# A change to a kernel

A Trainium2 kernel in raw Bass. Each change is traced through the code before it is run; then its result is given, and at the end why.

## The inputs

The reference program's inputs, by name, type and shape:

~~~text
x: float32 [32, 128, 128]
cond_1024: float32 [32, 128]
ctx_1024: float32 [32, 77, 128]
L0_xcond_W_mod: float32 [128, 768]
L0_xcond_b_mod: float32 [768]
L0_xcond_W_qkv: float32 [128, 384]
L0_xcond_b_qkv: float32 [384]
L0_xcond_W_proj: float32 [128, 128]
L0_xcond_b_proj: float32 [128]
L0_xcond_W_qc: float32 [128, 128]
L0_xcond_b_qc: float32 [128]
L0_xcond_W_kvc: float32 [128, 256]
L0_xcond_b_kvc: float32 [256]
L0_xcond_W_cproj: float32 [128, 128]
L0_xcond_b_cproj: float32 [128]
L0_xcond_W_mlp1: float32 [128, 512]
L0_xcond_b_mlp1: float32 [512]
L0_xcond_W_mlp2: float32 [512, 128]
L0_xcond_b_mlp2: float32 [128]
~~~

## The kernel

This version passes the check below. Parts that the changes do not touch are left out, as marked.

~~~python
from contextlib import ExitStack
import concourse.bass as bass
from concourse import mybir
B, T, C = 32, 128, 128
H, D = 16, 8
S = 77
F = 512
G = 2
NPAIR = B // G
GT, GS = G * T, G * S
NF = F // 128
MG = 4
NGRP = B // MG
NU = 4
# ... lines 15 to 19 left out
HALF = 64
# ... lines 21 to 39 left out
MISC = [("max_c1", "back3", 0), ("proj_c", "back4", 1),
# ... lines 41 to 48 left out
class Pair:
# ... lines 50 to 54 left out
    def exists(self):
        return not isinstance(self.n, int) or 0 <= self.n < NPAIR
    def first(self, m=1):
        return isinstance(self.n, int) and self.n < m
    def shift(self, d):
        return Pair(self.i, self.k + d)
class Slot:
    def __init__(self, i, k):
        here = Pair(i, k)
        self.pairs = {"far": here.shift(2), "ahead": here.shift(1), "here": here,
# ... lines 65 to 72 left out
    def last(self, n=0):
        return isinstance(self.i, int) and 2 * self.i + self.k == LAST_SLOT - n
    def before(self):
        return Slot(self.i, self.k - 1)
    def use_before(self, uses, stream, u):
        at = next(n for n, (name, _, unit) in enumerate(uses) if (name, unit) == (stream, u))
        slot = self
        for _ in range(3 * len(uses)):
            at -= 1
            if at < 0:
                slot, at = slot.before(), at + len(uses)
            name, whose, unit = uses[at]
            if slot.pairs[whose].exists():
                return name, slot.pairs[whose], unit
        return None
    def job_before(self, name):
        names = [m[0] for m in MISC]
        slot, at = self, names.index(name)
        for _ in range(4 * len(MISC)):
            at -= 1
            if at < 0:
                slot, at = slot.before(), len(MISC) - 1
            job, whose, bank = MISC[at]
            if bank == BANK[name] and slot.pairs[whose].exists():
                return job, slot.pairs[whose]
# ... lines 98 to 106 stand in the diff
    for s in range(2 * LOOP[1], LAST_SLOT + 1):
        emit(Slot(s // 2, s % 2))
def block_kernel(nc, x, cond, ctx, w_mod, b_mod, w_qkv, b_qkv, w_proj, b_proj, w_qc, b_qc, w_kvc, b_kvc,
                 w_cproj, b_cproj, w_mlp1, b_mlp1, w_mlp2, b_mlp2, out):
# ... lines 111 to 113 left out
    with es:
# ... lines 115 to 118 left out
        sems = {}
# ... lines 120 to 123 left out
        ctx_sb = sb("ctx_sb", [S, B, C])
        cond_sb = sb("cond_sb", [B, C])
        wmod_sb = sb("wmod_sb", [C, 6 * C])
        wqkv_sb = sb("wqkv_sb", [C, 3 * C])
        wproj_sb = sb("wproj_sb", [C, C])
        wqc_sb = sb("wqc_sb", [C, C])
        wkvc_sb = sb("wkvc_sb", [C, 2 * C])
        wcproj_sb = sb("wcproj_sb", [C, C])
        w1_sb = sb("w1_sb", [C, F])
        w2_sb = sb("w2_sb", [128, NF, C])
        wdh = sb("wdh", [C, 4, C])
        bmod_sb = sb("bmod_sb", [C, 6])
        bdh = sb("bdh", [C, 4])
        bv_sb = sb("bv_sb", [C, 2])
        bo_sb = sb("bo_sb", [C, 3])
        b1_sb = sb("b1_sb", [128, NF])
        bo2 = sb("bo2", [C, 2])
        ident = sb("ident", [128, 128])
        ident16 = sb("ident16", [128, 128], bf16)
# ... lines 143 to 145 left out
        mod = sb("mod", [C, 6, B])
        gb_a = sb("gb_a", [C, B])
# ... lines 148 to 152 left out
        v_m = pairbuf("v_m", [T, G, H, 32])
        vc_m = pairbuf("vc_m", [T, G, H, 32])
# ... lines 155 to 163 left out
        qkcp = sb("qkcp", [C, 2, 3, GT], bf16)
# ... lines 165 to 178 left out
        for kind in ("s", "c"):
            att[kind] = dict(sum=sb(f"{kind}_sum", [128, G, 2, T]),
                             rden=sb(f"{kind}_rden", [T, 2 * G, 8]),
                             o=sb(f"{kind}_o", [T, 2 * G, 8, D]))
        oT = sb("oT", [C, GT])
        ocT = sb("ocT", [C, GT])
        gate_bc = sb("gate_bc", [128, B, C])
        gb_bc = sb("gb_bc", [128, B, C])
        wg = sb("wg", [C, G, C])
        bc3 = sb("bc3", [C, 3], bf16)
        bcr = sb("bcr", [C, 1])
        bc_rows = sb("bc_rows", [128, C], bf16)
# ... lines 191 to 197 left out
        hT = [t[:].rearrange("p h a t -> p (h a t)").bitcast(f32)[:, 0:NF * MG * T].rearrange(
            "p (k t) -> p k t", k=NF) for t in qk_st]
        m_y = pairbuf("m_y", [C, MG * T])
        m_out = pairbuf("m_out", [T, MG, C])
        wide = [es.enter_context(nc.psum_tensor(f"wide{i}", [128, 2, 512], f32)) for i in range(2)]
        ps_max, ps_st = wide
        ps_o = es.enter_context(nc.psum_tensor("ps_o", [128, 512], f32))
# ... lines 205 to 211 stand in the diff
                     "smax_ps smaxc_ps st_ps stc_ps pv_ps pvc_ps ot_ps obt_ps oct_ps obct_ps "
                     "xmT_set qk0_set v_set cT_set kvc0_set x1T_set qc0_set exp_set expc_set "
                     "sum_set sumc_set oT_set ocT_set "
                     "qch_set kch_set gbc_ps gbc_set wg_set xb_set qkr_set kcr_set qcr_set mx_set mxc_set nmh_set nm_set nmch_set nmc_set nmT_set "
# ... lines 216 to 226 left out
        def w(eng, name, value):
            eng.wait_ge(sems[name], value)
        def hold(eng, name, value):
            eng.wait_ge(sems[name], value)
            eng.sem_inc(sems[f"held_{eng.engine.name}"], 1)
# ... lines 232 to 240 left out
        def batch(p, b):
            return bass.ds(2 * p.n + b, 1) if not isinstance(p.n, int) else slice(2 * p.n + b, 2 * p.n + b + 1)
        def batches(p):
            return bass.ds(2 * p.n, G) if not isinstance(p.n, int) else slice(2 * p.n, 2 * p.n + G)
        def column(tile, p, b):
            return tile[:, batch(p, b)]
        def bass_view(vt, keys):
            return bass.AP(vt, 0, [[G * H * 32, keys], [64, G * NM], [32 + 2 * D, 2], [1, D]])
        key_parts = [qkcp[:, 1, n].rearrange("c (b k) -> c b k", b=G)[:, :, 0:S] for n in range(3)]
        u32 = mybir.dt.uint32
# ... lines 251 to 258 stand in the diff
                             x[n * q4:(n + 1) * q4].rearrange("b t c -> t b c")).then_inc(sems[f"x_in{n}"], 16)
                sp.dma_start(ctx_sb[:, n * q4:(n + 1) * q4],
                             ctx[n * q4:(n + 1) * q4].rearrange("b t c -> t b c")).then_inc(sems[f"c_in{n}"], 16)
# ... lines 262 to 290 stand in the diff
                        sp.dma_start(dst[c:128:ROWSTEP], parts[:].rearrange("c a p t -> c (a p) t")[:, a:b + 4:b + 3 - a]
                                     ).then_inc(sems[name], 16)
            def max_rows(dst, b, src, name):
                for r in range(2):
                    sp.dma_start(dst[KROWS + r:128:HALF, :, 0, b * T:(b + 1) * T],
                                 src[r * H:(r + 1) * H, b]).then_inc(sems[name], 16)
            def slot(s):
                a, h, f, e = (s.pair(n) for n in ("ahead", "here", "back2", "back3"))
                if f:
                    if f.first(2):
                        w(sp, "zq_set", 4)
                        w(sp, "zk_set", 4)
                    hold(sp, "kc2_set", f.n + 1)
                    hold(sp, "qch_set", f.n + 1)
                    if not f.first(2):
                        w(sp, "stc_ps", 2 * NU * (f.n - 1))
                    stack(qkc_st[f.par], qkcp, f"qkc_in{f.par}", 0)
                if e:
                    w(sp, "nmcT_set", 2 * e.n + 2)
                    max_rows(qkc_st[e.par], 1, nmcT, f"mc_in{e.par}1")
                if f:
                    w(sp, "qc1_set", f.n + 1)
                    stack(qkc_st[f.par], qkcp, f"qkc_in{f.par}", 1)
                    w(sp, "qc2_set", f.n + 1)
                    stack(qkc_st[f.par], qkcp, f"qkc_in{f.par}", 2)
                if h:
                    w(sp, "nmT_set", 2 * h.n + 1)
                    max_rows(qk_st[h.par], 0, nmT, f"m_in{h.par}0")
                if a:
                    if a.first(2):
                        w(sp, "zq_set", a.n + 1)
                        w(sp, "zk_set", a.n + 1)
                    hold(sp, "qk0_set", a.n + 1)
                    if not a.first(2):
                        w(sp, "st_ps", 2 * NU * (a.n - 1))
                    stack(qk_st[a.par], qkp, f"qk_in{a.par}", 0)
                if h:
                    w(sp, "nmT_set", 2 * h.n + 2)
                    max_rows(qk_st[h.par], 1, nmT, f"m_in{h.par}1")
                if a:
                    w(sp, "qk1_set", a.n + 1)
                    stack(qk_st[a.par], qkp, f"qk_in{a.par}", 1)
                    w(sp, "qk2_set", a.n + 1)
                    stack(qk_st[a.par], qkp, f"qk_in{a.par}", 2)
# ... lines 335 to 341 stand in the diff
                at = bass.ds(g, 1) if not isinstance(g, int) else slice(g, g + 1)
                dst = out.rearrange("(g b) t c -> g t b c", b=MG)[at].rearrange("o t b c -> t (o b) c")
                sp.dma_start(dst, src).then_inc(sems[f"out{par}"], 16)
            with sp.Fori(0, NGRP // 2) as i:
                store(2 * i, 0)
                store(2 * i + 1, 1)
            w(sp, "out0", 16 * (NGRP // 2))
            w(sp, "out1", 16 * (NGRP // 2))
        @block.gpsimd
        def _(pool):
            nc.gpsimd.memset(ident[:], 0.0).then_inc(sems["z_pool"], 1)
            pool.wait_ge(sems["z_pool"], 1)
            nc.gpsimd.affine_select(out=ident[:], in_=ident[:], compare_op=ALU.not_equal, fill=1.0, base=0,
                                    pattern=[[-1, 128]], channel_multiplier=1).then_inc(sems["z_pool"], 1)
            pool.wait_ge(sems["z_pool"], 2)
            nc.gpsimd.tensor_copy(ident16[:], ident[:]).then_inc(sems["id_set"], 1)
            nc.gpsimd.memset(eps_sb[:], EPS).then_inc(sems["z_pool"], 1)
            nc.gpsimd.memset(mhalf[:], -0.5).then_inc(sems["z_pool"], 1)
            pool.wait_ge(sems["z_pool"], 4)
            def rstd(kind, p):
                L = ln[kind]
                w(pool, f"{kind}_mv_set", p.n + 1)
                nc.gpsimd.tensor_tensor(L["ve"][:], L["mv"][:, :, 1], eps_sb[0:L["rows"], 0:G],
                                        ALU.add).then_inc(sems[f"{kind}_ve_set"], 1)
# ... lines 366 to 374 left out
            def parts(p, whole, dst, rest, ready, name, loaded):
# ... lines 376 to 378 left out
                elif name == "kc":
                    w(pool, "pad_set", 1)
# ... lines 381 to 386 left out
            def split_max(p, b, mxt, nmt, counted, high, both, taken):
                if not p.first():
                    w(pool, taken, 2 * p.n + b - 1)
                hold(pool, counted, NU * p.n + 2 * b + 2)
# ... lines 391 to 393 left out
            def m_rstd_step(g):
                w(pool, "m_mv_set", g + 1)
                nc.gpsimd.tensor_tensor(m_ve[:], m_mv[:, :, 1], eps_sb[:, 0:MG], ALU.add).then_inc(sems["m_ve_set"], 1)
                w(pool, "m_ve_set", g + 1)
# ... lines 398 to 406 stand in the diff
                nc.gpsimd.tensor_tensor(xs[:, batches(p)], xs[:, batches(p)], gb_bc[:, batches(p)],
                                        ALU.add).then_inc(sems["xb_set"], 1)
            def slot(s):
                far, a, h, d, f = (s.pair(n) for n in ("far", "ahead", "here", "back1", "back2"))
                if f:
                    parts(f, qcx[:], [qkcp[:, 0, n] for n in range(3)], qcr[:], "qc0_set", "qc", "qkc_in")
# ... lines 413 to 431 left out
                if far:
                    rstd("x", far)
# ... lines 434 to 438 left out
                if far:
                    if far.first():
                        pool.wait_ge(sems["wq_in"], 16 * 3)
                        for n, (src, at) in enumerate(((wqkv_sb, 0), (wqkv_sb, C), (wqc_sb, 0), (wkvc_sb, 0))):
                            for s_ in range(2):
                                last = nc.gpsimd.tensor_copy(
                                    wdh[:, n, HALF * s_:HALF * (s_ + 1)].rearrange("c (d m) -> c d m", d=D),
                                    src[:, at:at + C].rearrange("c (m s d) -> c s d m", s=2, d=D)[:, s_])
                            last.then_inc(sems["wdh_set"], 1)
                        for par in range(2):
                            nc.gpsimd.memset(qk_st[par][:, :, 1].bitcast(u32), 0x3F803F80).then_inc(sems["zk_set"], 1)
                        for par in range(2):
                            nc.gpsimd.memset(qkc_st[par][:, :, 1].bitcast(u32), 0).then_inc(sems["z_pool"], 1)
                        pool.wait_ge(sems["z_pool"], 6)
                        for par in range(2):
                            nc.gpsimd.memset(qkc_st[par][:, :, 1].rearrange("c m (b k) -> c m b k", b=G)[:, :, :, 0:S],
                                             1.0).then_inc(sems["zk_set"], 1)
            slots(pool, slot)
# ... lines 457 to 459 left out
        def _(dve):
            for st in qk_st + qkc_st:
                nc.vector.memset(st[:, :, 0].bitcast(u32), 0).then_inc(sems["zq_set"], 1)
            dve.wait_ge(sems["cond_t"], 1)
            nc.vector.tensor_copy(condT[:], ps_max[:, 0, 0:B]).then_inc(sems["condT_set"], 1)
            dve.wait_ge(sems["tanh_set"], 1)
            nc.vector.tensor_scalar(tanh_c[:], tanh_c[:], 0.5, 0.5, ALU.mult, ALU.add).then_inc(sems["sig_set"], 1)
            dve.wait_ge(sems["sig_set"], 1)
            nc.vector.tensor_tensor(siluT[:], tanh_c[:], condT[:], ALU.mult).then_inc(sems["silu_set"], 1)
            def tables():
                dve.wait_ge(sems["mod_ps"], 1)
                dve.wait_ge(sems["bm_in"], 16)
                for k in range(6):
                    last = nc.vector.tensor_scalar(mod[:, k], ps_max[:, 0, k * B:(k + 1) * B], bmod_sb[:, k:k + 1],
                                                   1.0 if k in (1, 4) else 0.0, ALU.add, ALU.add)
# ... lines 475 to 481 stand in the diff
                nc.vector.tensor_scalar(gb_m[:], mod[:, 5], bo_sb[:, 2:3], None, ALU.mult).then_inc(sems["gb_set"], 1)
                nc.vector.tensor_copy(bc3[:, 0:1], bo2[:, 1:2]).then_inc(sems["bc1_set"], 1)
                dve.wait_ge(sems["bc1_set"], 1)
                nc.vector.tensor_tensor(bcr[:], bo2[:, 1:2], bc3[:, 0:1], ALU.subtract).then_inc(sems["bcr_set"], 1)
                dve.wait_ge(sems["bcr_set"], 1)
                nc.vector.tensor_copy(bc3[:, 1:2], bcr[:]).then_inc(sems["bc2_set"], 1)
                dve.wait_ge(sems["bc2_set"], 1)
                nc.vector.tensor_tensor(bc3[:, 2:3], bcr[:], bc3[:, 1:2], ALU.subtract).then_inc(sems["bc3_set"], 1)
                nc.vector.memset(ones[:], 1.0)
# ... lines 491 to 497 stand in the diff
                    last = nc.vector.bn_stats(L["stats"][:, b], src(b))
                last.then_inc(sems[f"{kind}_stats_set"], 1)
            def aggregate(kind, p):
# ... lines 501 to 514 left out
            def arrived(name, p, rest_at):
                if p.first():
                    dve.wait_ge(sems[f"{name}0"], 16)
                elif isinstance(p.n, int) and p.n == rest_at:
# ... lines 519 to 524 left out
            def maxima(p, u, ready, mxt, keys, done, split):
                b, r = divmod(u, 2)
                w(dve, ready, 2 * (NU * p.n + u + 1))
                if r == 0 and not p.first():
                    w(dve, split, 2 * p.n + b - 1)
                src = ps_max[:].rearrange("q s (j k) -> q (s j) k", j=4)[:, :, 0:keys]
                nc.vector.reduce_max(mxt[:, b].rearrange("q (x r) -> q r x", r=2)[:, r], src, AX.X,
                                     negate=True).then_inc(sems[done], 1)
            def attention_out(p, kind, job, ready, rden_name, name, taken):
                src = ps_misc[BANK[job]][:].rearrange("q (r m x) -> q r m x", r=2 * G, x=2 * D)
                w(dve, ready, p.n + 1)
                nc.vector.reciprocal(att[kind]["rden"][:], src[:, :, :, D]).then_inc(sems[rden_name], 1)
# ... lines 537 to 539 left out
                nc.vector.tensor_tensor(att[kind]["o"][:], src[:, :, :, 0:D],
                                        att[kind]["rden"][:].unsqueeze(3).to_broadcast([T, 2 * G, 8, D]),
                                        ALU.mult).then_inc(sems[name], 1)
            def rest(psum, bias, part, dst):
                return nc.vector.scalar_tensor_tensor(dst, psum, bias, part, ALU.add, ALU.subtract)
            def residual(p, ready, job, name):
                w(dve, ready, p.n + 1)
                nc.vector.tensor_tensor(xs[:, batches(p)], xs[:, batches(p)],
                                        ps_misc[BANK[job]][:, 0:GT].rearrange("t (b c) -> t b c", b=G),
                                        ALU.add).then_inc(sems[name], 1)
            def around(tiles, keys, n, done):
                for vt in tiles:
                    last = nc.vector.memset(vt[:], 0.0)
                last.then_inc(sems["z_dve"], 1)
                dve.wait_ge(sems["z_dve"], n)
                for vt in tiles:
                    for s_ in range(2):
                        last = nc.vector.memset(vt[0:keys].rearrange("t b (m s) n -> t (b m) s n", s=2)[
                            :, :, s_, 2 * D * s_ + D:2 * D * s_ + D + 1], 1.0)
                last.then_inc(sems[done], 1)
            def group(g):
                return bass.ds(MG * g, MG) if not isinstance(g, int) else slice(MG * g, MG * g + MG)
            def one(g, b):
                at = bass.ds(MG * g + b, 1) if not isinstance(g, int) else slice(MG * g + b, MG * g + b + 1)
# ... lines 564 to 581 left out
            def m_residual(g, par, first=False):
                w(dve, "m_yt_ps", g + 1)
                if not first:
                    w(dve, f"out{par}", 16 * (g // 2) if isinstance(g, int) else 8 * (g - par))
                nc.vector.tensor_tensor(m_out[par][:], xs[:, group(g)],
                                        ps_yt[:, :].rearrange("t (b c) -> t b c", b=MG), ALU.add).then_inc(sems["m_out_set"], 1)
            def slot(s):
                far, a, h, d, f, e, z = (s.pair(n) for n in ("far", "ahead", "here", "back1", "back2", "back3", "back4"))
                for t in range(BEATS):
# ... lines 591 to 613 left out
                    if use:
                        maxima(*use, "smaxc_ps", mxc, S, "mxc_set", "nmc_set")
                    if t == 4 and a:
# ... lines 617 to 619 left out
                        rest(ps_misc[BANK["qk"]][:, 0:GT], bdh[:, 0:1], qkp[:, 0, 0], qkr[:, 0])
                        rest(ps_misc[BANK["qk"]][:, GT:2 * GT], bdh[:, 1:2], qkp[:, 1, 0],
                             qkr[:, 1]).then_inc(sems["qkr_set"], 1)
                    if t == 0 and a:
# ... lines 624 to 629 stand in the diff
                        aggregate("ctx", h)
                    if t == 1 and far:
# ... lines 632 to 645 stand in the diff
            m_residual(0, 0, True)
            m_norm(3, 1)
            m_residual(1, 1, True)
# ... lines 649 to 651 left out
                m_norm(2 * i + 3, 1)
                m_residual(2 * i + 1, 1)
            m_residual(NGRP - 2, 0)
# ... lines 655 to 662 stand in the diff
                    w(act, pv, NU * p.n + u - 1)
                nc.scalar.activation(dst[u % 2][:].rearrange("k x q -> k (x q)"), ps_st[:].rearrange("k s x -> k (s x)"),
                                     ACT.Exp, scale=SCALE).then_inc(sems[name], 1)
            def values(dst, keys, src):
                return nc.scalar.activation(
                    bass_view(dst, keys), src.rearrange("t (x s d) -> t x s d", s=2, d=D), ACT.Copy)
            def empty_max(p, b, job, ready, dst, name, loaded):
# ... lines 670 to 673 left out
                nc.scalar.activation(dst[:, b], ps_misc[BANK[job]][:].bitcast(bf16)[0:2 * H, 0:T],
                                     ACT.Copy).then_inc(sems[name], 1)
            def sums(p, kind, src, ready, name, taken):
                w(act, ready, NU * p.n + NU)
                if not p.first():
                    w(act, taken, p.n)
                nc.scalar.activation(att[kind]["sum"][:].rearrange("c b r q -> c (b r q)"), src[:, :],
                                     ACT.Copy).then_inc(sems[name], 1)
            def copy(dst, src, ready, p, name, taken):
# ... lines 683 to 685 left out
                nc.scalar.activation(dst, src, ACT.Copy).then_inc(sems[name], 1)
            def one(tile, g, b):
                return tile[:, bass.ds(MG * g + b, 1) if not isinstance(g, int) else slice(MG * g + b, MG * g + b + 1)]
            def m_modulate(g, par, first=False):
                w(act, "m_nt_ps", g + 1)
                for b in range(MG):
                    last = nc.scalar.activation(m_nT[par][:, b * T:(b + 1) * T], ps_nt[:, b * T:(b + 1) * T], ACT.Identity,
# ... lines 693 to 698 stand in the diff
                                         bias=b1_sb[:, k:k + 1]).then_inc(sems["m_hT_set"], 1)
            def m_gate(g, par, first=False):
                w(act, "m_y_ps", g + 1)
                for b in range(MG):
                    last = nc.scalar.activation(m_y[par][:, b * T:(b + 1) * T], ps_y[:, b * T:(b + 1) * T], ACT.Identity,
                                                bias=one(gb_m, g, b), scale=one(mod[:, 5], g, b))
                last.then_inc(sems["m_y_set"], 1)
# ... lines 706 to 713 stand in the diff
                    if t == 6 and s.last(2):
                        m_modulate(0, 0, True)
                    if t == 3 and s.last(1):
                        m_modulate(1, 1)
                    if t == 5 and s.last(1):
                        m_gelu(0, 0, range(0, 2))
                    if t == 0 and z:
# ... lines 721 to 727 stand in the diff
                    if t == 1 and e:
                        empty_max(e, 1, "max_c1", "mtc_ps", nmcT, "nmcT_set", "mc_in")
                    if t == 2 and d:
                        copy(cT[:], ps_misc[BANK["ctx_t"]][:, 0:GS], "ctxt_ps", d, "cT_set", "kvc_ps")
                    if t == 2 and a:
# ... lines 733 to 738 left out
                        for b in range(G):
                            last = nc.scalar.activation(xmT[:, b * T:(b + 1) * T],
                                                        ps_misc[BANK["x_t"]][:, b * T:(b + 1) * T], ACT.Identity,
                                                        bias=column(mod[:, 0], a, b), scale=column(mod[:, 1], a, b))
# ... lines 743 to 745 left out
                    if t == 4 and d:
                        copy(oT[:], ps_misc[BANK["ob_t"]][:, 0:GT], "obt_ps", d, "oT_set", "proj_ps")
                    if t == 4 and a:
# ... lines 749 to 755 stand in the diff
                        nc.scalar.activation(qkp[:, 0, 0], src[:, 0:GT], ACT.Identity, bias=bdh[:, 0:1])
                        nc.scalar.activation(qkp[:, 1, 0], src[:, GT:2 * GT], ACT.Identity,
                                             bias=bdh[:, 1:2]).then_inc(sems["qk0_set"], 1)
                    if t == 5 and h:
                        empty_max(h, 1, "max_s1", "mts_ps", nmT, "nmT_set", "m_in")
                    if t == 6 and d:
                        w(act, "kvc_ps", d.n + 1)
# ... lines 763 to 768 stand in the diff
                        if not d.first(2):
                            w(act, "pvc_ps", NU * (d.n - 1))
                        values(vc_m[d.par], S, src[0:S, GS:GS + G * C]).then_inc(sems["kvc0_set"], 1)
                    if t == 7 and d:
                        w(act, "x1t_ps", d.n + 1)
                        nc.scalar.activation(x1T[:], ps_misc[BANK["x1_t"]][:, 0:GT], ACT.Copy).then_inc(sems["x1T_set"], 1)
# ... lines 775 to 777 left out
                    if use:
                        exps(*use, "st_ps", p_s, "exp_set", "pv_ps")
# ... lines 780 to 784 left out
                    if t == 3 and a:
                        w(act, "v_ps", a.n + 1)
                        if a.first():
                            act.wait_ge(sems["zv_set"], 1)
                        if not a.first(2):
                            w(act, "pv_ps", NU * (a.n - 1))
# ... lines 791 to 798 stand in the diff
            m_gate(0, 0)
            m_gelu(1, 1)
            m_modulate(2, 0)
# ... lines 802 to 813 left out
        def _(pe):
            mm, tr = nc.tensor.matmul, nc.tensor.transpose
            pe.wait_ge(sems["id_set"], 1)
            pe.wait_ge(sems["wm_in"], 16 * 2)
            tr(ps_max[:, 0, 0:B], cond_sb[:], ident[0:B, 0:B]).then_inc(sems["cond_t"], 1)
            pe.wait_ge(sems["silu_set"], 1)
            for k in range(6):
                last = mm(ps_max[:, 0, k * B:(k + 1) * B], wmod_sb[:, k * C:(k + 1) * C], siluT[:], start=True, stop=True)
            last.then_inc(sems["mod_ps"], 1)
            def bank(s, name):
# ... lines 824 to 828 left out
                return ps_misc[BANK[name]]
            def scores(p, u, st, keys, counted):
                b, r = divmod(u, 2)
                for j in range(4):
                    for s_ in range(2):
                        lo, m = HALF * s_, 2 * j + r
                        last = mm(ps_max[:, s_, j * T:j * T + keys], st[p.par][lo:lo + KROWS, m, 0, b * T:(b + 1) * T],
# ... lines 836 to 838 left out
            def scores_t(p, u, st, counted):
                b, r = divmod(u, 2)
                for j in range(4):
                    for s_ in range(2):
                        lo, m = HALF * s_, 2 * j + r
                        last = mm(ps_st[:, s_, j * T:(j + 1) * T], st[p.par][lo:lo + HALF, m, 1, b * T:(b + 1) * T],
                                  st[p.par][lo:lo + HALF, m, 0, b * T:(b + 1) * T], start=True, stop=True)
                        if j == 3:
                            last.then_inc(sems[counted], 1)
            def values(p, u, probs, vt, counted):
                b, r = divmod(u, 2)
                at = u * T
                for s_ in range(2):
                    for j in range(4):
# ... lines 853 to 858 stand in the diff
                    name, q, unit = before
                    w(pe, names[name], NU * q.n + unit + 1)
            def m_transpose(g, par, first=False):
                w(pe, "m_n_set", g + 1)
                if not first:
                    w(pe, "m_nT_set", g)
                for b in range(MG):
                    last = tr(ps_nt[:, b * T:(b + 1) * T], m_n[par][:, b], ident[:])
# ... lines 867 to 872 stand in the diff
                    mm(ps_h[k], w1_sb[:, k * 128:(k + 1) * 128], m_nT[par][:], start=True,
                       stop=True).then_inc(sems["m_h_ps"], 1)
            def m_down(g, par, first=False):
                if not first:
                    w(pe, "m_y_set", g)
                for k in range(NF):
                    w(pe, "m_hT_set", NF * g + k + 1)
                    last = mm(ps_y[:, :], w2_sb[:, k], hT[par][:, k], start=(k == 0), stop=(k == NF - 1))
                last.then_inc(sems["m_y_ps"], 1)
            def m_back(g, par, first=False):
# ... lines 883 to 885 left out
                for b in range(MG):
                    last = tr(ps_yt[:, b * C:(b + 1) * C], m_y[par][:, b * T:(b + 1) * T], ident[:])
                last.then_inc(sems["m_yt_ps"], 1)
            def slot(s):
                a, h, d, f, e, z = (s.pair(n) for n in ("ahead", "here", "back1", "back2", "back3", "back4"))
                max_read = {"self": "mx_set", "cross": "mxc_set"}
                exp_read = {"self": "exp_set", "cross": "expc_set"}
                def transposed(job, kind, p, rows, counted):
                    dst = bank(s, job)
                    w(pe, f"{kind}_n_set", p.n + 1)
                    for b in range(G):
                        last = tr(dst[:, b * rows:(b + 1) * rows], ln[kind]["xn"][:, b], ident[0:rows, 0:rows])
                    last.then_inc(sems[counted], 1)
                def flip(job, p, srcs, ready, counted):
                    dst = bank(s, job)
                    w(pe, ready, p.n + 1)
                    for n, src in enumerate(srcs):
                        last = tr(dst[:, n * 128:(n + 1) * 128], src, ident[:])
# ... lines 904 to 909 left out
                def project(job, p, weights, src, ready, counted, cols=GT):
                    dst = bank(s, job)
                    w(pe, ready, p.n + 1)
                    mm(dst[:, 0:cols], weights, src, start=True, stop=True).then_inc(sems[counted], 1)
                def max_t(job, p, b, src, ready, counted):
                    dst = bank(s, job)
                    w(pe, ready, 2 * p.n + b + 1)
                    tr(dst[:].bitcast(bf16)[0:2 * H, 0:T], src[:, b].rearrange("q r h -> q (r h)"),
                       ident16[:]).then_inc(sems[counted], 1)
                for t in range(BEATS):
# ... lines 920 to 927 left out
                    if use:
# ... lines 929 to 931 left out
                            w(pe, f"qkc_in{p.par}", 16 * NCMB * (p.turn + 1))
                        scores(p, u, qkc_st, S, "smaxc_ps")
                    use = s.unit(self_exp(t))
# ... lines 935 to 940 stand in the diff
                    use = s.unit(cross_exp(t))
                    if use:
                        p, u = use
# ... lines 944 to 948 left out
                    if use:
                        p, u = use
                        w(pe, "exp_set", NU * p.n + u + 1)
# ... lines 952 to 957 left out
                        values(p, u, p_s, v_m, "pv_ps")
                    use = s.unit(cross_pv(t))
                    if use:
                        p, u = use
                        w(pe, "expc_set", NU * p.n + u + 1)
# ... lines 963 to 966 left out
                        values(p, u, p_c, vc_m, "pvc_ps")
# ... lines 968 to 970 left out
                    if s.last(1):
                        if t in (0, 1):
                            pe.wait_ge(sems["mxc_set"], NU * NPAIR)
# ... lines 974 to 976 left out
                        if t in (5, 6):
                            pe.wait_ge(sems["expc_set"], NU * NPAIR)
# ... lines 979 to 991 left out
                    if t == 1 and d:
                        transposed("ctx_t", "ctx", d, S, "ctxt_ps")
# ... lines 994 to 999 left out
                    if t == 2 and a:
                        dst = bank(s, "v")
                        w(pe, "xmT_set", a.n + 1)
                        for b in range(G):
                            last = mm(dst[:, b * C:(b + 1) * C], xmT[:, b * T:(b + 1) * T], wqkv_sb[:, 2 * C:3 * C],
# ... lines 1005 to 1008 left out
                    if t == 3 and a:
# ... lines 1010 to 1012 left out
                        mm(dst[:, 0:GT], wdh[:, 0], xmT[:], start=True, stop=True)
                        mm(dst[:, GT:2 * GT], wdh[:, 1], xmT[:], start=True, stop=True).then_inc(sems["qk_ps"], 1)
                    if t == 4 and h:
                        max_t("max_s1", h, 1, nm, "nm_set", "mts_ps")
                    if t == 4 and d:
# ... lines 1018 to 1020 left out
                        for b in range(G):
                            last = mm(dst[:, b * C:(b + 1) * C], oT[:, b * T:(b + 1) * T], wg[:, b], start=True, stop=True)
                        last.then_inc(sems["proj_ps"], 1)
                    if t == 5 and d:
                        dst = bank(s, "kv_c")
                        w(pe, "cT_set", d.n + 1)
                        mm(dst[:, 0:GS], wdh[:, 3], cT[:], start=True, stop=True)
                        for b in range(G):
                            last = mm(dst[0:S, GS + b * C:GS + (b + 1) * C], cT[:, b * S:(b + 1) * S],
                                      wkvc_sb[:, C:2 * C], start=True, stop=True)
# ... lines 1031 to 1034 left out
                        flip_sums("oc_t", "c", e, "sumc_set", "oct_ps")
                    if t == 6 and d:
                        transposed("x1_t", "x1", d, T, "x1t_ps")
                    if t == 7 and e:
# ... lines 1039 to 1062 stand in the diff
            m_up(1, 1, chunks=range(2, NF))
            pe.wait_ge(sems["x2_set"], NPAIR)
            m_back(0, 0, True)
# ... lines 1066 to 1081 left out
_INS = ["x", "cond_1024", "ctx_1024"] + ["L0_xcond_" + n for n in (
    "W_mod", "b_mod", "W_qkv", "b_qkv", "W_proj", "b_proj", "W_qc", "b_qc", "W_kvc", "b_kvc", "W_cproj", "b_cproj",
    "W_mlp1", "b_mlp1", "W_mlp2", "b_mlp2")]
# ... lines 1085 to 1098 left out
~~~

## The check

Each version is built for the chip and then run in the instruction-level simulator with its race detector on. The run must end, and the outputs must be finite and agree with the reference within bounds. A version can fail by a data race, a semaphore race, a deadlock, NaN or inf, wrong values, a read of memory that it has not written, or a refusal by the build. The simulator fills memory that was never written with NaN and refuses most reads of bytes that still belong to an earlier tile.

## Change 1, to the kernel above

~~~diff
--- before.py
+++ after.py
@@ -98,9 +98,11 @@
         return None
 FIRST_SLOT, LAST_SLOT = -2, NPAIR + 3
 LOOP = (2, (NPAIR - 2) // 2)
-def slots(engine, emit):
+def slots(engine, emit, between=None):
     for s in range(FIRST_SLOT, 2 * LOOP[0]):
         emit(Slot(s // 2, s % 2))
+        if between:
+            between(s)
     with engine.Fori(LOOP[0], LOOP[1]) as i:
         emit(Slot(i, 0))
         emit(Slot(i, 1))
@@ -205,7 +207,7 @@
         ps_misc = [es.enter_context(nc.psum_tensor(f"ps_misc{i}", [128, 512], f32)) for i in range(3)]
         ps_nt, ps_y, ps_yt = ps_misc[2], ps_o, ps_misc[0]
         ps_h = [wide[k // 2][:, k % 2] for k in range(4)]
-        for name in ("w_in wm_in wq_in bm_in bd_in b_in x_in0 x_in1 x_in2 x_in3 c_in0 c_in1 c_in2 c_in3 z_pool z_dve zq_set zk_set zv_set zvc_set "
+        for name in ("w_in wm_in wq_in bm_in bd_in b_in bc_in b1_in w12_in x_in0 x_in1 x_in2 x_in3 c_in0 c_in1 c_in2 c_in3 z_pool z_dve zq_set zk_set zv_set zvc_set "
                      "pad_set id_set wdh_set cond_t condT_set "
                      "tanh_set sig_set silu_set mod_ps mod_set bo_ps bo_set gb_set bc1_set bcr_set bc2_set bc3_set bc_ps bc_set "
                      "xt_ps qk_ps v_ps ctxt_ps kvc_ps proj_ps x1t_ps qc_ps projc_ps mts_ps mtc_ps "
@@ -251,8 +253,6 @@
         block = es.enter_context(nc.Block())
         @block.sync
         def _(sp):
-            def o_rows(src):
-                return src.rearrange("(j r m) c -> r j m c", r=2, m=2 * D)
             q4 = B // 4
             def load(n):
                 sp.dma_start(xs[:, n * q4:(n + 1) * q4],
@@ -262,29 +262,14 @@
             sp.dma_start(cond_sb[:], cond).then_inc(sems["wm_in"], 16)
             sp.dma_start(wmod_sb[:], w_mod).then_inc(sems["wm_in"], 16)
             load(0)
-            for dst, src in ((wqkv_sb, w_qkv), (wqc_sb, w_qc), (wkvc_sb, w_kvc)):
-                sp.dma_start(dst[:], src).then_inc(sems["wq_in"], 16)
+            sp.dma_start(wqkv_sb[:], w_qkv).then_inc(sems["wq_in"], 16)
             with nc.allow_non_contiguous_dma(reason="bias columns"):
                 sp.dma_start(bmod_sb[:], b_mod.rearrange("(k c) -> c k", k=6)).then_inc(sems["bm_in"], 16)
-                for n, (src, at) in enumerate(((b_qkv, 0), (b_qkv, C), (b_qc, 0), (b_kvc, 0))):
+                for n, (src, at) in enumerate(((b_qkv, 0), (b_qkv, C))):
                     for s_ in range(2):
                         sp.dma_start(bdh[HALF * s_:HALF * (s_ + 1), n:n + 1],
                                      src[at:at + C].rearrange("(m s d o) -> s d m o", s=2, d=D, o=1)[s_]
                                      ).then_inc(sems["bd_in"], 16)
-                for n, (src, at) in enumerate(((b_qkv, 2 * C), (b_kvc, C))):
-                    for r in range(2):
-                        sp.dma_start(bv_sb[r * C // 2:(r + 1) * C // 2, n:n + 1],
-                                     o_rows(src[at:at + C].rearrange("(c o) -> c o", o=1))[r]).then_inc(sems["b_in"], 16)
-                for n, src in enumerate((b_proj, b_cproj, b_mlp2)):
-                    sp.dma_start(bo_sb[:, n:n + 1], src.rearrange("(c o) -> c o", o=1)).then_inc(sems["b_in"], 16)
-                sp.dma_start(b1_sb[:], b_mlp1.rearrange("(k c) -> c k", k=NF)).then_inc(sems["b_in"], 16)
-            for dst, src in ((wproj_sb, w_proj), (wcproj_sb, w_cproj)):
-                for r in range(2):
-                    sp.dma_start(dst[r * C // 2:(r + 1) * C // 2], o_rows(src)[r]).then_inc(sems["w_in"], 16)
-            sp.dma_start(w1_sb[:], w_mlp1).then_inc(sems["w_in"], 16)
-            sp.dma_start(w2_sb[:], w_mlp2.rearrange("(k f) c -> f k c", k=NF)).then_inc(sems["w_in"], 16)
-            for n in range(1, 4):
-                load(n)
             def stack(dst, parts, name, last):
                 for c, (a, b) in enumerate(COMBOS):
                     if max(a, b) == last:
@@ -335,7 +320,7 @@
                 if f:
                     w(sp, "nmcT_set", 2 * f.n + 1)
                     max_rows(qkc_st[f.par], 0, nmcT, f"mc_in{f.par}0")
-            slots(sp, slot)
+            slots(sp, slot, lambda s: load(s + 2) if -1 <= s <= 1 else None)
             def store(g, par):
                 w(sp, "m_out_set", g + 1)
                 src = m_out[par][:]
@@ -398,9 +383,11 @@
                 nc.gpsimd.tensor_tensor(m_rstd[:], m_ve[:], mhalf[:, 0:MG], ALU.pow).then_inc(sems["m_rstd_set"], 1)
             def gated(p):
                 if p.first():
-                    w(pool, "gbc_set", 8)
+                    w(pool, "gbc_set", 9)
                 else:
                     w(pool, "proj_ps", p.n)
+                    if isinstance(p.n, int) and p.n == 1:
+                        w(pool, "gbc_set", 16)
                 nc.gpsimd.tensor_tensor(wg[:], wproj_sb[:].unsqueeze(1).to_broadcast([C, G, C]), gate_bc[:, batches(p)],
                                         ALU.mult).then_inc(sems["wg_set"], 1)
                 w(pool, "x_n_set", p.n + 1)
@@ -475,7 +462,7 @@
                 last.then_inc(sems["mod_set"], 1)
             def bias_tables():
                 dve.wait_ge(sems["bo_ps"], 1)
-                nc.vector.tensor_tensor(bo2[:], ps_max[:, 1, 0:2], bo_sb[:, 0:2], ALU.add).then_inc(sems["bo_set"], 1)
+                nc.vector.tensor_tensor(bo2[:], ps_misc[2][:, 0:2], bo_sb[:, 0:2], ALU.add).then_inc(sems["bo_set"], 1)
                 dve.wait_ge(sems["bo_set"], 1)
                 dve.wait_ge(sems["mod_set"], 1)
                 nc.vector.tensor_scalar(gb_a[:], mod[:, 2], bo2[:, 0:1], None, ALU.mult)
@@ -491,7 +478,7 @@
                 nc.vector.memset(bc_rows[:], 0.0).then_inc(sems["z_dve"], 1)
                 dve.wait_ge(sems["bc_ps"], 1)
                 dve.wait_ge(sems["z_dve"], 2)
-                nc.vector.tensor_copy(bc_rows[0:3], ps_max[:, 1].bitcast(bf16)[0:3, 0:C]).then_inc(sems["bc_set"], 1)
+                nc.vector.tensor_copy(bc_rows[0:3], ps_misc[2][:].bitcast(bf16)[0:3, 0:C]).then_inc(sems["bc_set"], 1)
             def stats(kind, p, src):
                 L = ln[kind]
                 for b in range(G):
@@ -624,6 +611,7 @@
                         normalise("x", a, x_of(a), "xt_ps")
                         if a.first():
                             tables()
+                            around(v_m, T, 1, "zv_set")
                     if t == 2 and h:
                         arrived("c_in", h, 2 * LOOP[0] - 1)
                         stats("ctx", h, ctx_of(h))
@@ -632,14 +620,13 @@
                         arrived("x_in", far, 2 * LOOP[0])
                         stats("x", far, x_of(far))
                         aggregate("x", far)
-                        if far.first():
-                            around(v_m, T, 1, "zv_set")
                     if t == 7 and h:
                         normalise("ctx", h, ctx_of(h), "ctxt_ps")
-                if a and a.first():
-                    bias_tables()
-                    nc.vector.memset(qkcp[:].bitcast(u32), 0).then_inc(sems["pad_set"], 1)
-                    around(vc_m, S, 3, "zvc_set")
+                    if t == 0 and h and h.first():
+                        bias_tables()
+                    if t == 4 and h and h.first():
+                        nc.vector.memset(qkcp[:].bitcast(u32), 0).then_inc(sems["pad_set"], 1)
+                        around(vc_m, S, 3, "zvc_set")
             slots(dve, slot)
             dve.wait_ge(sems["x2_set"], NPAIR)
             m_norm(2, 0)
@@ -655,8 +642,30 @@
             m_residual(NGRP - 1, 1)
         @block.scalar
         def _(act):
+            def o_rows(src):
+                return src.rearrange("(j r m) c -> r j m c", r=2, m=2 * D)
+            for dst, src in ((wqc_sb, w_qc), (wkvc_sb, w_kvc)):
+                act.dma_start(dst[:], src).then_inc(sems["wq_in"], 16)
             act.wait_ge(sems["condT_set"], 1)
             nc.scalar.activation(tanh_c[:], condT[:], ACT.Tanh, scale=0.5).then_inc(sems["tanh_set"], 1)
+            with nc.allow_non_contiguous_dma(reason="bias columns"):
+                for n, (src, at) in enumerate(((b_qkv, 2 * C), (b_kvc, C))):
+                    for r in range(2):
+                        act.dma_start(bv_sb[r * C // 2:(r + 1) * C // 2, n:n + 1],
+                                      o_rows(src[at:at + C].rearrange("(c o) -> c o", o=1))[r]).then_inc(sems["b_in"], 16)
+                for n, src in enumerate((b_proj, b_cproj, b_mlp2)):
+                    act.dma_start(bo_sb[:, n:n + 1], src.rearrange("(c o) -> c o", o=1)).then_inc(sems["b_in"], 16)
+                for dst, src in ((wproj_sb, w_proj), (wcproj_sb, w_cproj)):
+                    for r in range(2):
+                        act.dma_start(dst[r * C // 2:(r + 1) * C // 2], o_rows(src)[r]).then_inc(sems["w_in"], 16)
+                for n, src in ((2, b_qc), (3, b_kvc)):
+                    for s_ in range(2):
+                        act.dma_start(bdh[HALF * s_:HALF * (s_ + 1), n:n + 1],
+                                      src[0:C].rearrange("(m s d o) -> s d m o", s=2, d=D, o=1)[s_]
+                                      ).then_inc(sems["bc_in"], 16)
+                act.dma_start(b1_sb[:], b_mlp1.rearrange("(k c) -> c k", k=NF)).then_inc(sems["b1_in"], 16)
+            act.dma_start(w1_sb[:], w_mlp1).then_inc(sems["w12_in"], 16)
+            act.dma_start(w2_sb[:], w_mlp2.rearrange("(k f) c -> f k c", k=NF)).then_inc(sems["w12_in"], 16)
             def exps(p, u, ready, dst, name, pv):
                 w(act, ready, 2 * (NU * p.n + u + 1))
                 if u >= 2 or not p.first():
@@ -693,6 +702,8 @@
                                                 bias=one(mod[:, 3], g, b), scale=one(mod[:, 4], g, b))
                 last.then_inc(sems["m_nT_set"], 1)
             def m_gelu(g, par, chunks=range(NF)):
+                if isinstance(g, int) and g == 0:
+                    act.wait_ge(sems["b1_in"], 16)
                 for k in chunks:
                     w(act, "m_h_ps", NF * g + k + 1)
                     nc.scalar.activation(hT[par][:, k], ps_h[k], ACT.Gelu_apprx_tanh,
@@ -706,8 +717,8 @@
             def spread(rounds):
                 for n in rounds:
                     w(act, "gbc_ps", n + 1)
-                    nc.scalar.activation((gate_bc, gb_bc)[n // 4][:, 8 * (n % 4):8 * (n % 4) + 8].rearrange("p b c -> p (b c)"),
-                                         ps_st[:].rearrange("p s x -> p (s x)"), ACT.Copy).then_inc(sems["gbc_set"], 1)
+                    nc.scalar.activation((gate_bc, gb_bc)[n // 8][:, 4 * (n % 8):4 * (n % 8) + 4].rearrange("p b c -> p (b c)"),
+                                         ps_st[:, n % 2], ACT.Copy).then_inc(sems["gbc_set"], 1)
             def slot(s):
                 a, h, d, f, e, z = (s.pair(n) for n in ("ahead", "here", "back1", "back2", "back3", "back4"))
                 for t in range(BEATS):
@@ -721,7 +732,9 @@
                         copy(ocT[:], ps_misc[BANK["obc_t"]][:, 0:GT], "obct_ps", z, "ocT_set", "projc_ps")
                     if t == 0 and f:
                         w(act, "qc_ps", f.n + 1)
-                        if not f.first():
+                        if f.first():
+                            act.wait_ge(sems["bc_in"], 16 * 4)
+                        else:
                             w(act, "qcr_set", f.n)
                         nc.scalar.activation(qcx[:], ps_misc[BANK["q_c"]][:, 0:GT], ACT.Identity,
                                              bias=bdh[:, 2:3]).then_inc(sems["qc0_set"], 1)
@@ -749,7 +762,7 @@
                         w(act, "qk_ps", a.n + 1)
                         src = ps_misc[BANK["qk"]]
                         if a.first():
-                            act.wait_ge(sems["bd_in"], 16 * 8)
+                            act.wait_ge(sems["bd_in"], 16 * 4)
                         else:
                             q = a.shift(-1)
                             w(act, f"qk_in{q.par}", 16 * NCMB * (q.turn + 1))
@@ -763,6 +776,7 @@
                         src = ps_misc[BANK["kv_c"]]
                         if d.first():
                             act.wait_ge(sems["zvc_set"], 1)
+                            act.wait_ge(sems["bc_in"], 16 * 4)
                         else:
                             w(act, "kcr_set", d.n)
                         nc.scalar.activation(kcx[:], src[:, 0:GS], ACT.Identity, bias=bdh[:, 3:4])
@@ -791,8 +805,12 @@
                         values(v_m[a.par], T, ps_misc[BANK["v"]][:, 0:G * C]).then_inc(sems["v_set"], 1)
                     if t == 5 and e:
                         sums(e, "c", ps_o, "pvc_ps", "sumc_set", "oct_ps")
+                    if h and h.first() and t in (3, 4):
+                        spread((2 * t, 2 * t + 1))
+                    if d and d.first() and 1 <= t <= 3:
+                        spread((8 + 2 * t, 9 + 2 * t))
                 if a and a.first():
-                    spread(range(8))
+                    spread(range(6))
                 if s.last(1):
                     m_gelu(0, 0, range(2, NF))
             slots(act, slot)
@@ -853,6 +871,18 @@
                         last = mm(ps_o[32 * j:32 * j + 32, at:at + T], vt[p.par][:, b, 4 * j + 2 * r + s_],
                                   probs[u % 2][:, 4 * s_ + j], start=(s_ == 0), stop=(s_ == 1))
                 last.then_inc(sems[counted], 1)
+            def spread(rounds):
+                for n in rounds:
+                    if n == 6:
+                        pe.wait_ge(sems["gb_set"], 1)
+                    if n >= 2:
+                        w(pe, "gbc_set", n - 1)
+                    for k in range(4):
+                        b = 4 * (n % 8) + k
+                        src = (mod[:, 2], gb_a[:])[n // 8]
+                        last = mm(ps_st[:, n % 2, k * C:(k + 1) * C], src[:, b:b + 1].to_broadcast([C, 128]), ident[:],
+                                  start=True, stop=True)
+                    last.then_inc(sems["gbc_ps"], 1)
             def ring_free(s, uses, stream, u, names):
                 before = s.use_before(uses, stream, u)
                 if before:
@@ -867,6 +897,8 @@
                 last.then_inc(sems["m_nt_ps"], 1)
             def m_up(g, par, first=False, chunks=range(NF)):
                 w(pe, "m_nT_set", g + 1)
+                if first:
+                    pe.wait_ge(sems["w12_in"], 16 * 2)
                 for k in chunks:
                     if not first:
                         w(pe, "m_hT_set", NF * g - NF + k + 1)
@@ -935,6 +967,8 @@
                     if use:
                         p, u = use
                         ring_free(s, EXP_RING, "self", u, exp_read)
+                        if u == 0 and p.first(2):
+                            w(pe, "gbc_set", 10 if p.first() else 16)
                         if u % 2 == 0:
                             w(pe, f"m_in{p.par}{u // 2}", 16 * 2 * (p.turn + 1))
                         scores_t(p, u, qk_st, "st_ps")
@@ -1039,24 +1073,27 @@
                         flip_out("obc_t", "c", e, "oc_set", "obct_ps")
                     if t == 7 and d:
                         project("q_c", d, wdh[:, 2], x1T[:], "x1T_set", "qc_ps")
+                    if h and h.first():
+                        if t == 0:
+                            pe.wait_ge(sems["w_in"], 16 * 4)
+                            pe.wait_ge(sems["b_in"], 16 * 7)
+                            mm(ps_misc[2][:, 0:1], wproj_sb[:], bv_sb[:, 0:1], start=True, stop=True)
+                            mm(ps_misc[2][:, 1:2], wcproj_sb[:], bv_sb[:, 1:2], start=True, stop=True).then_inc(sems["bo_ps"], 1)
+                        if t == 1:
+                            pe.wait_ge(sems["bc3_set"], 1)
+                            tr(ps_misc[2][:].bitcast(bf16)[0:3, 0:C], bc3[:], ident16[:]).then_inc(sems["bc_ps"], 1)
+                        if t == 2:
+                            pe.wait_ge(sems["bc_set"], 1)
+                        if t == 3:
+                            spread((6, 7))
+                        if t == 4:
+                            spread((8, 9))
+                    if d and d.first() and 1 <= t <= 3:
+                        if t == 1:
+                            pe.wait_ge(sems["exp_set"], NU)
+                        spread((8 + 2 * t, 9 + 2 * t))
                 if a and a.first():
-                    pe.wait_ge(sems["w_in"], 16 * 6)
-                    pe.wait_ge(sems["b_in"], 16 * 8)
-                    mm(ps_max[:, 1, 0:1], wproj_sb[:], bv_sb[:, 0:1], start=True, stop=True)
-                    mm(ps_max[:, 1, 1:2], wcproj_sb[:], bv_sb[:, 1:2], start=True, stop=True).then_inc(sems["bo_ps"], 1)
-                    pe.wait_ge(sems["bc3_set"], 1)
-                    tr(ps_max[:, 1].bitcast(bf16)[0:3, 0:C], bc3[:], ident16[:]).then_inc(sems["bc_ps"], 1)
-                    pe.wait_ge(sems["bc_set"], 1)
-                    pe.wait_ge(sems["gb_set"], 1)
-                    for n in range(8):
-                        if n:
-                            w(pe, "gbc_set", n)
-                        for k in range(8):
-                            b = 8 * (n % 4) + k
-                            src = (mod[:, 2], gb_a[:])[n // 4]
-                            last = mm(ps_st[:, k // 4, (k % 4) * C:(k % 4 + 1) * C],
-                                      src[:, b:b + 1].to_broadcast([C, 128]), ident[:], start=True, stop=True)
-                        last.then_inc(sems["gbc_ps"], 1)
+                    spread(range(6))
             slots(pe, slot)
             pe.wait_ge(sems["sumc_set"], NPAIR)
             m_down(0, 0, True)
~~~

### Trace

1. The diff in order.
- `slots` gains `between`, called after python slots -2..3.
- Semaphores `bc_in`, `b1_in`, `w12_in` are added.
- SP drops most weight and bias loads, and `load(1..3)` moves behind slots -1, 0, 1.
- `gated` waits for `gbc_set` 9, then 16.
- `bias_tables` uses `ps_misc[2]` in place of `ps_max[:, 1]`.
- On DVE, `around(v_m)` moves to slot -1, and the bias, pad and `vc_m` work to slot 0.
- ACT issues the moved DMAs and waits for `b1_in`, `bc_in` and `bd_in` 64.
- `spread` becomes 16 rounds of 4 batches, one bank of `ps_st` each, on ACT and PE.
- PE gains `w12_in`, a `gbc_set` guard before the first self exps, and the bias matmuls in slot 0.

2. DMA counts. `wq_in`: one on SP plus two on ACT, and the wait is 16*3. `bd_in`: 2 columns x 2 halves = 4, wait 64. `bc_in`: 4, wait 64. `b_in`: 4 + 3 = 7, wait 16*7. `w_in`: 2 x 2 = 4, wait 64. `b1_in` is 1 and `w12_in` is 2. Each visible wait asks for the full total, so two queues sharing `wq_in` cannot satisfy it early. The Trainium skill's page on DMA says only the full count means the data landed. All counts match.

3. Readers of the moved data. `bdh` columns 2 and 3 are read on ACT in slot 2 (`f.first()`) and slot 1 (`d.first()`), each after `bc_in`. `b1_sb` is read in `m_gelu(0, ...)` after `b1_in`. `w1_sb` is guarded in `m_up` under `first`. The first call must have `first`, since otherwise its wait value `NF * 0 - NF + k + 1` is not positive for any k. `w2_sb` is read later on PE. `wproj_sb` on Pool follows `gbc_set` 9, hence PE's slot 0 wait for `w_in`. `bo_sb` on DVE follows `bo_ps`, hence `b_in`.

4. Late x loads. One quarter is 8 batches, 4 pairs. `far` is pair 4 at slot 2, where `arrived` has `rest_at` 4; ctx pair 4 is first used in slot 4, and `rest_at` is 3. `load(3)` is issued after SP's slot 1. That slot needs `nmT_set` 4 and `qk2_set` 3, both slot 1 products, not DVE slot 2. No cycle is visible. The body of `arrived` past its first lines is left out.

5. Spread coverage. PE runs rounds 0..5 after slot -1, 6,7 and 8,9 at beats 3 and 4 of slot 0, and 10..15 at beats 1..3 of slot 1. ACT: `2 * t` gives 6 and 8, `8 + 2 * t` gives 10, 12, 14. Same sets, same order. Round n writes `ps_st[:, n % 2]`, one 2 KiB bank, after `gbc_set` n-1, which means round n-2 was read. Round 15 fills batches 28..31 of `gb_bc`.

6. Do rounds 0..5 read `mod` unordered, now that the `gb_set` wait sits at n == 6? PE in slot -1 already waited for `xmT_set`, and ACT made `xmT` from `mod`; its own `mod_set` wait is in left-out lines. `gb_a` is first read in round 8, after `gb_set`.

7. `ps_st` against exps. The beat maps are left out. Slot 34 waits at beats 5,6 for all `expc_set`, `max_s1` is read by ACT at beat 5, and `max_c1` at beat 1: this fits cross exps at beats 1..4 and self exps at 5, 6, 7, 0. Then pair 0 unit 0 is at slot 0 beat 5, after round 9 was issued, and its wait of 10 is reachable. Unit 3 is at slot 1 beat 0, so `exp_set` 4 at the end of beat 1 is reachable, and it precedes round 10. Pair 1 unit 0 waits for 16 at slot 1 beat 5. Neither direction leaves an overwrite.

8. Does `gated` stall Pool before PE reaches round 8? Round 8 is behind `max_t("max_s1", h, ...)`, which needs `nm_set` from Pool. If `gated` served `here` ahead of that split, the old wait on `proj_ps` p.n would already deadlock: PE issues `max_s1` before the previous pair's projection in beat 4. So `gated` comes after the split, or serves `back1`. `gbc_set` 9 covers all of `gate_bc` and `gb_bc` batches 0..3. Pair 1 waits for 16 anyway, after `proj_ps` 1, beyond PE's round 15. Pair 0 reads only batches 0,1.

9. DVE order. `z_dve` goes to 1 in slot -1 (`around(v_m, T, 1)`), 2 at `bc_rows` in slot 0, 3 at `around(vc_m, S, 3)`. ACT's `zv_set` wait is at slot -1 beat 3, after DVE beat 0. `pad_set` at slot 0 beat 4 precedes Pool's `qkcp` writes for pair 0 context in slot 1, guarded by Pool's wait for `pad_set`.

10. Handshake in slot 0. DVE ends beat 0 in `bias_tables` and stays until `bc_ps`, at the end of PE beat 1. Does PE beat 1 need later DVE work? `x_t` of pair 1 needs the normalise in DVE beat 0, issued before `bias_tables`. Score unit 1 needs `mx_set` 1, unit 0's maximum. If DVE takes that maximum in beat 0 it is done; if it lagged one beat this would be a cycle. The DVE lines placing the self maxima are left out, so no fault is shown, but this stays a risk.

11. Is `ps_misc[2]` free? In slot -1 only pair 0's x_t, v and qk exist. PE's `gbc_set` waits at the tail of slot -1 put ACT's slot -1 reads first. DVE's `qkr` read precedes Pool's parts and the stacks behind `qk_in0`, which the first scores need; their beat looks like 0. From beat 0 to the end of beat 2 no live bank 2 job may be issued: `bank()` knows nothing of these extra writes. Jobs of back pairs do not exist in slot 0, but x_t and v of pair 1 do. The map rows are left out. The `bo` result itself is read before `bc3_set`, and the transpose waits for that; `bc_set` closes the last read. Moving off `ps_max` also avoids the score ring.

12. New operands. PE writes fp32 matmul columns and a bf16 transpose of 128 columns, an even count, into one bank; DVE reads bf16 from PSUM, which the Trainium skill's page on PSUM allows. ACT copies 512 fp32 from one bank to 4 x 128 columns. ACT may issue plain DMAs by the page on DMA. Three further semaphores leave the list below the 256 on the core, of which some are reserved.

13. Weighing. No printed line gives a fault. The riskiest new access is round 10 into `ps_st` after pair 0's exps; `pe.wait_ge(sems["exp_set"], NU)` stands before it. Possible failures remain in unseen lines: a race on `ps_misc[2]` with a pair 1 job, or the beat 0/1 cycle on `mx_set`. The forecast is a pass.

Verdict before the run: it passes the check (chance of passing: 79 in 100).

### Result

The version passed the check.

## Why change 1 passed

A near version failed with a data race:

~~~text
PsumBankConflict: PSUM bank conflict (core 0): Activation READ(wide1) and the earlier PE WRITE(wide1) both use PSUM bank 2, partitions 0-31, and nothing orders them: the earlier instruction is PE instruction #103 and engine Activation is only synchronized with PE instructions through #92.
Prior Instruction I-3483 :  PE Matmult out=[dt.float32@wide1_set+384:[[1024, 128], [1, 128]]] in=[dt.bfloat16@qk_st0_set+3072:[[4096, 64], [1, 128]], dt.bfloat16@qk_st0_set+3328:[[4096, 64], [1, 128]]] start_tensor_calc=True stop_tensor_calc=True tile_size=(64, 128) tile_position=(0, 0)  update:S[st_ps]++1
[cut]
~~~

From that version to this one:

~~~diff
--- before.py
+++ after.py
@@ -968,4 +968,6 @@
                         p, u = use
                         ring_free(s, EXP_RING, "self", u, exp_read)
+                        if u == 0 and p.first(2):
+                            w(pe, "gbc_set", 10 if p.first() else 16)
                         if u % 2 == 0:
                             w(pe, f"m_in{p.par}{u // 2}", 16 * 2 * (p.turn + 1))
@@ -1088,4 +1090,6 @@
                             spread((8, 9))
                     if d and d.first() and 1 <= t <= 3:
+                        if t == 1:
+                            pe.wait_ge(sems["exp_set"], NU)
                         spread((8 + 2 * t, 9 + 2 * t))
                 if a and a.first():
~~~

The riskiest sharing is `ps_st` (`wide1`): gate rounds of one bank each, alternating between its two banks, now interleave with pair 0's attention. In `spread`, `w(pe, "gbc_set", n - 1)` before round 9 waits for `gbc_set` 8, so only rounds 0 to 7 are known to be read. After `spread((8, 9))` the reads of rounds 8 and 9 are still open. For pair 0 unit 0, `ring_free` finds no earlier existing use and adds no wait. `w(pe, "gbc_set", 10 if p.first() else 16)` closes this.

The near version lacks it. Its message names a PE write at `wide1_set+384` from `qk_st0_set`, which is the `scores_t` matmul with j = 3, s_ = 0, against an Activation read ordered only through PE #92. Likely the read is round 8's ACT copy of `ps_st[:, 0]`: four round 9 matmuls and seven score matmuls make the 11 steps from #92 to #103.

The second added wait, `pe.wait_ge(sems["exp_set"], NU)`, asks for pair 0's exps before round 10, which PE's `exp_set` wait before the `values` of pair 0 unit 3 in the same beat already asks for. Its removal alone was not run.

The rule comes from the message, and the Trainium skill's PSUM page agrees: two engines on one bank and quadrant need an order.

On a chip. No chip run of this version is shown, and a pass in the simulator leaves that open.

The trace in hindsight. Step 7 decided it, with the wait of 10 before pair 0 unit 0. Step 5 gives the count behind it.

Step 7 is false in "Slot 34": `LAST_SLOT` is 16 + 3 = 19, so `s.last(1)` is slot 18. The beat inference does not depend on it.

Steps 7, 8, 10 and 11 leaned on left-out beat maps, Pool order, DVE maxima and `MISC` rows. The pass settles for the simulator the doubts on the `mx_set` cycle in step 10 and the `ps_misc[2]` sharing in step 11.

To carry over. When one-time work is interleaved with a pipeline on shared PSUM banks, check both handovers: the last setup reads before the first pipeline write, and the last pipeline reads before setup resumes. A double-buffer wait of n - 1 leaves the last two rounds' reads open.
